# A change to a kernel

A Trainium2 kernel in Tile. Each change is traced through the code before it is run; then its result is given, and at the end why.

## The inputs

The reference program's inputs, by name, type and shape:

~~~text
x: float32 [128, 128, 2048]
itok_B_0_15: int32 [128]
itok_B_8_3872: int32 [128]
L0_cond_weights: float32 [16, 128, 128]
L1_cond_log_dt: float32 [128]
L1_cond_C: float32 [128, 64, 2]
L1_cond_log_A_real: float32 [128, 64]
L1_cond_A_imag: float32 [128, 64]
L1_cond_D: float32 [128]
~~~

## The kernel

This version passes the check below.

~~~python
import math
from contextlib import ExitStack, nullcontext
import concourse.bass as bass
import concourse.tile as tile
from concourse import mybir
from concourse.masks import make_identity
F32 = mybir.dt.float32
FR = mybir.dt.float32r
I32 = mybir.dt.int32
U8 = mybir.dt.uint8
AF = mybir.ActivationFunctionType
ALU = mybir.AluOpType
PSUM = bass.MemoryType.PSUM
DRAM = bass.MemoryType.DRAM
P = 128
NB = 128
T = 2048
SEGS = (4, 4)
NSEG = len(SEGS)
HG = 8
NPIECE = 16
NREP = 32
FILL = (4, 4)
PRIO = 200
PACE = 4
GEN1 = 5
PINS = "av"
SWAP = [k ^ 1 for k in range(32)]
NST = 64
SEG0 = [2 * P * sum(SEGS[:k]) for k in range(NSEG)]
MAGIC = 12582912.0
LOG2E = 1.4426950408889634
LN2_HI = 0.693359375
LN2_LO = -2.12194440e-4
def _inv2pi():
    v = 1.0 / (2.0 * math.pi)
    c1 = math.floor(v * 2**14) / 2**14
    c2 = math.floor((v - c1) * 2**26) / 2**26
    return c1, c2, v - c1 - c2
C1, C2, C3 = _inv2pi()
def _body(ctx, tc, x, cond, lens, w0, log_dt, cmat, log_ar, a_im, dvec, out):
    nc = tc.nc
    H = P
    const = ctx.enter_context(tc.tile_pool(name="const", bufs=1))
    dram = ctx.enter_context(tc.tile_pool(name="dram", bufs=1, space=DRAM))
    ps_y = ctx.enter_context(tc.tile_pool(name="ps_y", bufs=1, space=PSUM))
    ps_u = ctx.enter_context(tc.tile_pool(name="ps_u", bufs=2, space=PSUM))
    ps_a = ctx.enter_context(tc.tile_pool(name="ps_a", bufs=4, space=PSUM))
    xin_pool = ctx.enter_context(tc.tile_pool(name="xin", bufs=3))
    wb_pool = ctx.enter_context(tc.tile_pool(name="wb", bufs=4))
    xt_d = [dram.tile([H, P, n, P], F32, name=f"xt{s}") for s, n in enumerate(2 * m for m in SEGS)]
    kp_d = dram.tile([H, 383], F32, name="kp_d")
    rep_d = [dram.tile([NREP, HG, 383], F32, name=f"rep{g}") for g in range(H // HG)]
    tab_d = dram.tile([H // HG, P, 6, HG * 16], F32, name="tab_d")
    car_d = [dram.tile([H, P, NB], F32, name=f"car{s}") for s in range(NSEG - 1)]
    ident = const.tile([P, P], F32, name="ident")
    make_identity(nc, ident)
    lr = const.tile([P, H], F32, name="lr")
    li = const.tile([P, H], F32, name="li")
    mask = [const.tile([P, 2, m, NB], U8, name=f"mask{s}") for s, m in enumerate(SEGS)]
    gidx = const.tile([1, NB], I32, name="gidx")
    wsb = const.tile([P, 16, P], F32, name="wsb")
    def bcast(src, n):
        return bass.AP(tensor=src.tensor, offset=src.offset, ap=[[0, P], [1, n]])
    pinned = [False]
    picks = []
    def pin(ins):
        return tc.keep_in_program_order(ins) if pinned[0] else ins
    def dma(*args):
        return pin(nc.sync.dma_start(*args))
    def mm(*args, **kw):
        return pin(nc.tensor.matmul(*args, **kw))
    def tr(*args):
        return pin(nc.tensor.transpose(*args))
    def acopy(*args):
        return pina(nc.scalar.copy(*args))
    def vec(op, *args):
        return pinv(getattr(nc.vector, op)(*args))
    def pina(ins):
        return tc.keep_in_program_order(ins) if pinned[0] and "a" in PINS else ins
    def pinv(ins):
        return tc.keep_in_program_order(ins) if pinned[0] and "v" in PINS else ins
    class First:
        def __init__(self, s, pools):
            self.s, self.pools = s, pools
            self.nch = 2 * SEGS[s]
            self.bs = P // self.nch
            self.ng = NB // self.bs
            self.banks = self.nch // 4
            self.xb = 8 // self.nch
            self.n = NB * self.banks
            self.at = 0
            self.fetched = 0
            self.xi, self.wb = {}, {}
            self.stage = None
        def fetch(self):
            s, b0 = self.s, self.fetched * self.xb
            if b0 >= NB:
                return
            assert self.fetched <= (self.at // self.banks) // self.xb + 2
            self.fetched += 1
            ts = self.nch * P
            xi = xin_pool.tile([P, self.xb, ts], F32, tag="xi", name=f"xi{s}_{b0}")
            dma(xi, x[b0 : b0 + self.xb, :, SEG0[s] : SEG0[s] + ts].rearrange("b c t -> c b t"))
            for k in range(self.xb):
                b = b0 + k
                wb = wb_pool.tile([P, P], F32, tag="wb", name=f"wb{s}_{b}")
                with tc.issue_after(picks[-4].ins) if len(picks) >= 4 else nullcontext():
                    at = nc.gpsimd.value_load(gidx[0:1, b : b + 1], min_val=0, max_val=15 * P)
                    picks.append(
                        pin(nc.gpsimd.tensor_copy(wb, wsb.rearrange("p k d -> p (k d)")[:, bass.ds(at, P)]))
                    )
                self.xi[b], self.wb[b] = xi[:, k], wb
        def unit(self, ahead=2):
            b, half = divmod(self.at, self.banks)
            g, bi = divmod(b, self.bs)
            if bi == 0 and half == 0:
                self.stage = self.pools[g % len(self.pools)].tile([P, H, self.nch, self.bs], F32, tag="stage", name=f"stage{self.s}_{g}")
            while self.fetched <= b // self.xb + ahead and self.fetched * self.xb < NB:
                self.fetch()
            ps = ps_a.tile([P, 4, P], F32, tag="aux", name=f"l0_{self.s}_{b}_{half}")
            for k in range(4):
                c = half * 4 + k
                mm(ps[:, k, :], self.xi[b][:, c * P : (c + 1) * P], self.wb[b], start=True, stop=True)
            acopy(self.stage[:, :, half * 4 : half * 4 + 4, bi].rearrange("p d c -> p c d"), ps)
            self.at += 1
            if bi == self.bs - 1 and half == self.banks - 1:
                stores.extend((self.s, g, self.stage, k) for k in range(NPIECE))
    stores = []
    def store():
        if stores:
            s, g, stage, k = stores.pop(0)
            q = H // NPIECE
            hs = slice(k * q, (k + 1) * q)
            dma(
                xt_d[s][hs, :, g, :].rearrange("h t n -> t h n"),
                stage[:, hs].rearrange("p h c b -> p h (c b)"),
            )
    def prep(pool, tabp):
        v = nc.vector
        def small(name, w=NST, dt=F32, tag=None):
            return pool.tile([P, w], dt, tag=tag or name, name=name)
        nc.sync.dma_start(wsb, w0.rearrange("k c d -> c k d"))
        v.tensor_tensor(wsb, wsb, ident[:, None, :].to_broadcast([P, 16, P]), ALU.add)
        nc.sync.dma_start(gidx, cond.rearrange("(o b) -> o b", o=1))
        v.tensor_scalar(gidx, gidx, P, None, ALU.mult)
        yield
        lni = small("ci2", NB, I32)
        nc.sync.dma_start(lni, bcast(lens, NB))
        lnf = small("lnf", NB)
        v.tensor_copy(lnf, lni)
        ti = small("ti", T // P, I32)
        nc.gpsimd.iota(ti, [[P, T // P]], base=0, channel_multiplier=1)
        tf = small("tf", T // P)
        v.tensor_copy(tf, ti)
        for s in range(NSEG):
            for c in range(2 * SEGS[s]):
                k = SEG0[s] // P + c
                v.tensor_scalar(mask[s][:, c % 2, c // 2, :], lnf, tf[:, k : k + 1], None, ALU.is_gt)
        yield
        ldt = small("ldt", 1)
        nc.sync.dma_start(ldt, log_dt.rearrange("(h o) -> h o", o=1))
        cc = small("cc", 2 * NST)
        nc.sync.dma_start(cc, cmat.rearrange("h n r -> h (n r)"))
        la = small("la")
        nc.sync.dma_start(la, log_ar)
        ai = small("ai")
        nc.sync.dma_start(ai, a_im)
        def exp_parts(xv, w, tag):
            n, r, u = (pool.tile([P, 16 * NST], F32, tag="b4", bufs=6, name=f"e{k}_{tag}")[:, :w] for k in range(3))
            v.tensor_scalar(r, xv, -87.0, 88.0, ALU.max, ALU.min)
            v.tensor_scalar(n, r, LOG2E, MAGIC, ALU.mult, ALU.add)
            v.tensor_scalar(n, n, -MAGIC, None, ALU.add)
            v.scalar_tensor_tensor(r, n, -LN2_HI, r, ALU.mult, ALU.add)
            v.scalar_tensor_tensor(r, n, -LN2_LO, r, ALU.mult, ALU.add)
            v.tensor_scalar(u, r, 1.0 / 5040, None, ALU.mult)
            for k in (720, 120, 24, 6, 2):
                v.scalar_tensor_tensor(u, u, 1.0 / k, r, ALU.add, ALU.mult)
            v.scalar_tensor_tensor(r, u, 1.0, r, ALU.add, ALU.mult)
            sc = pool.tile([P, 16 * NST], I32, tag="b4", bufs=6, name=f"i_{tag}")
            v.tensor_scalar(sc[:, :w], n, 127.0, 8388608.0, ALU.add, ALU.mult)
            return r, sc[:, :w].bitcast(F32)
        def rnd(dst, src, grid=1.0):
            v.tensor_scalar(dst, src, MAGIC * grid, None, ALU.add)
            v.tensor_scalar(dst, dst, -MAGIC * grid, None, ALU.add)
        dt = small("dt", 1)
        p_, s_ = exp_parts(ldt, 1, "dt")
        v.scalar_tensor_tensor(dt, p_, 1.0, s_, ALU.add, ALU.mult)
        ea = small("ea")
        p_, s_ = exp_parts(la, NST, "la")
        v.scalar_tensor_tensor(ea, p_, 1.0, s_, ALU.add, ALU.mult)
        re = small("re")
        v.tensor_scalar(re, ea, dt[:, 0:1], -1.0, ALU.mult, ALU.mult)
        th = small("th")
        v.tensor_scalar(th, ai, dt[:, 0:1], None, ALU.mult)
        yield
        th1r = small("th1", NST, FR)
        v.tensor_copy(th1r, th)
        th1 = th1r.bitcast(F32)
        th2 = small("th2")
        v.tensor_sub(th2, th, th1)
        a0 = small("a0")
        a1 = small("a1")
        a2 = small("a2")
        fhi = small("fhi")
        flo = small("flo")
        v.tensor_scalar(a0, th1, C1, None, ALU.mult)
        rnd(a1, a0)
        v.tensor_sub(a0, a0, a1)
        v.tensor_scalar(a1, th2, C1, None, ALU.mult)
        v.scalar_tensor_tensor(a1, th1, C2, a1, ALU.mult, ALU.add)
        v.tensor_scalar(a2, th2, C2, None, ALU.mult)
        v.scalar_tensor_tensor(a2, th, C3, a2, ALU.mult, ALU.add)
        v.tensor_add(fhi, a0, a1)
        rnd(fhi, fhi, 2.0**-12)
        v.tensor_sub(a0, a0, fhi)
        v.tensor_add(a0, a0, a1)
        v.tensor_add(flo, a0, a2)
        yield
        NP9 = 9 * NST
        ang = pool.tile([P, 2, NP9], F32, tag="ang", name="ang")
        g = ang[:, 0, :]
        q = ang[:, 1, :]
        for k in range(9):
            v.tensor_scalar(g[:, k * NST : (k + 1) * NST], fhi, float(2**k), None, ALU.mult)
        rnd(q, g)
        v.tensor_sub(g, g, q)
        for k in range(9):
            gk = g[:, k * NST : (k + 1) * NST]
            v.scalar_tensor_tensor(gk, flo, float(2**k), gk, ALU.mult, ALU.add)
        rnd(q, g)
        v.tensor_sub(g, g, q)
        v.tensor_scalar(q, g, 0.25, None, ALU.add)
        tmp = pool.tile([P, 16 * NST], F32, tag="b4", bufs=6, name="tmp9")[:, :NP9]
        rnd(tmp, q)
        v.tensor_sub(q, q, tmp)
        v.tensor_scalar(ang, ang, 2.0 * math.pi, None, ALU.mult)
        v.tensor_scalar(ang, ang, -3.1415925, 3.1415925, ALU.max, ALU.min)
        yield
        sh = small("sh")
        nc.scalar.activation(sh, g[:, :NST], AF.Sin, scale=0.5)
        nc.scalar.activation(ang, ang, AF.Sin)
        sn, cs = g, q
        rem = pool.tile([P, 16 * NST], F32, tag="b4", bufs=6, name="rem")[:, :NP9]
        for k in range(9):
            v.tensor_scalar(rem[:, k * NST : (k + 1) * NST], re, float(2**k), None, ALU.mult)
        p_, s_ = exp_parts(rem, NP9, "mag")
        er = small("er")
        v.tensor_scalar(a0, s_[:, :NST], -1.0, None, ALU.add)
        v.tensor_mul(a1, p_[:, :NST], s_[:, :NST])
        v.tensor_add(a0, a0, a1)
        v.tensor_mul(a0, a0, cs[:, :NST])
        v.tensor_mul(a1, sh, sh)
        v.scalar_tensor_tensor(er, a1, -2.0, a0, ALU.mult, ALU.add)
        v.scalar_tensor_tensor(rem, p_, 1.0, s_, ALU.add, ALU.mult)
        v.tensor_mul(sn, sn, rem)
        v.tensor_mul(cs, cs, rem)
        yield
        def pw(k):
            return cs[:, k * NST : (k + 1) * NST], sn[:, k * NST : (k + 1) * NST]
        ccv = cc.rearrange("p (n r) -> p n r", r=2)
        c0, c1 = ccv[:, :, 0], ccv[:, :, 1]
        ei = pw(0)[1]
        nr, ni, csr, csi, cpr = (
            small(n, tag=t) for n, t in (("nr", "th"), ("ni", "th2"), ("csr", "flo"), ("csi", "la"), ("cpr", "re"))
        )
        cpi = small("cpi")
        v.tensor_mul(nr, c0, er)
        v.tensor_mul(a0, c1, ei)
        v.tensor_sub(nr, nr, a0)
        v.tensor_mul(ni, c0, ei)
        v.tensor_mul(a0, c1, er)
        v.tensor_add(ni, ni, a0)
        den = small("den", tag="fhi")
        v.tensor_mul(den, ea, ea)
        v.tensor_mul(a0, ai, ai)
        v.tensor_add(den, den, a0)
        v.tensor_mul(csr, ni, ai)
        v.tensor_mul(a0, nr, ea)
        v.tensor_sub(csr, csr, a0)
        v.tensor_mul(csi, ni, ea)
        v.tensor_mul(a0, nr, ai)
        v.tensor_add(csi, csi, a0)
        v.tensor_scalar(csi, csi, -1.0, None, ALU.mult)
        v.reciprocal(a1, den)
        v.tensor_mul(csr, csr, a1)
        v.tensor_mul(csi, csi, a1)
        yield
        def cmul(o_r, o_i, x_r, x_i, y_r, y_i, t):
            v.tensor_mul(o_r, x_r, y_r)
            v.tensor_mul(t, x_i, y_i)
            v.tensor_sub(o_r, o_r, t)
            v.tensor_mul(o_i, x_r, y_i)
            v.tensor_mul(t, x_i, y_r)
            v.tensor_add(o_i, o_i, t)
        l1r, l1i = pw(0)
        cmul(cpr, cpi, csr, csi, l1r, l1i, a0)
        gr, gi, hr, hi, zr, zi = (pool.tile([P, 16, NST], F32, tag="b4", bufs=6, name=f"pw{k}") for k in range(6))
        def scratch():
            return pool.tile([P, 8, NST], F32, tag="t2", name="ctmp")
        def cmul16(o, x, y):
            y = [a[:, None, :].to_broadcast([P, 8, NST]) for a in y]
            ctmp = scratch()
            for k in range(2):
                c = slice(8 * k, 8 * k + 8)
                cmul(o[0][:, c], o[1][:, c], x[0][:, c], x[1][:, c], *y, ctmp)
        def powers(o_r, o_i, k0):
            ctmp = scratch()
            v.memset(o_r[:, 0, :], 1.0)
            v.memset(o_i[:, 0, :], 0.0)
            b_r, b_i = pw(k0)
            v.tensor_copy(o_r[:, 1, :], b_r)
            v.tensor_copy(o_i[:, 1, :], b_i)
            for lev in range(1, 4):
                n = 2**lev
                b_r, b_i = (a[:, None, :].to_broadcast([P, n, NST]) for a in pw(k0 + lev))
                cmul(o_r[:, n : 2 * n, :], o_i[:, n : 2 * n, :], o_r[:, :n, :], o_i[:, :n, :],
                     b_r, b_i, ctmp[:, :n, :])
        powers(gr, gi, 0)
        yield
        powers(hr, hi, 4)
        yield
        def emit_table(idx, rows, name):
            tab = tabp.tile([P, H, 16], F32, tag="tab", name=f"tab_{name}")
            for qd in range(4):
                asm = pool.tile([P, 4, NST, 2], F32, tag="t2", name=f"asm_{name}_{qd}")
                for r, (src, f) in enumerate(rows):
                    v.tensor_scalar(asm[:, :, :, r], src[:, qd * 4 : qd * 4 + 4, :], f, None, ALU.mult)
                pt = ps_y.tile([P, 4, H], F32, tag=f"y{qd % 2}", name=f"pt_{name}_{qd}")
                for k in range(4):
                    nc.tensor.transpose(pt[:, k, :], asm[:, k].rearrange("p n r -> p (n r)"), ident)
                nc.scalar.copy(tab[:, :, qd * 4 : qd * 4 + 4].rearrange("p h k -> p k h"), pt)
                yield tab
            if idx is not None:
                nc.sync.dma_start(
                    tab_d[:, :, idx, :].rearrange("g p n -> p g n"),
                    tab.rearrange("p (g h) k -> p g (h k)", h=HG),
                )
        def run_table(holder, *args):
            for tab in emit_table(*args):
                holder[0] = tab
                yield
        hold = [None]
        yield from run_table(hold, 4, ((hr, 2.0), (hi, -2.0)), "a1c")
        a1c = hold[0]
        cmul16((zr, zi), (gr, gi), (csr, csi))
        yield
        yield from run_table(hold, None, ((zr, 1.0), (zi, 1.0)), "cg")
        cg = hold[0]
        zt = pool.tile([P, 127], F32, tag="zt", name="zt")
        v.memset(zt, 0.0)
        nc.sync.dma_start(kp_d[:, 0:127], zt)
        d1 = pool.tile([1, H], F32, tag="d1", name="d1")
        nc.sync.dma_start(d1, dvec.rearrange("(o h) -> o h", o=1))
        v.tensor_scalar(d1, d1, 1.0, None, ALU.add)
        for q4 in range(4):
            kp = ps_u.tile([16, 32, 16], F32, tag="u", name=f"kp{q4}")
            hq = slice(q4 * 32, q4 * 32 + 32)
            for k in range(32):
                h = q4 * 32 + k
                nc.tensor.matmul(kp[:, k, :], a1c[:, h, :], cg[:, h, :], start=True, stop=True)
            ksb = pool.tile([16, 32, 16], F32, tag="t2", name=f"ksb{q4}")
            nc.scalar.copy(ksb, kp)
            v.tensor_add(ksb[0:1, :, 0], ksb[0:1, :, 0], d1[:, hq])
            nc.sync.dma_start(kp_d[hq, 127:383].rearrange("h (i j) -> i h j", j=16), ksb)
            yield
        cmul16((zr, zi), (hr, hi), (cpr, cpi))
        yield
        yield from run_table(hold, 0, ((gr, 1.0), (gr, 1.0)), "gr")
        yield from run_table(hold, 1, ((gi, 1.0), (gi, 1.0)), "gi")
        yield from run_table(hold, 2, ((zr, 1.0), (zi, 1.0)), "a1b")
        yield from run_table(hold, 3, ((zi, -1.0), (zr, 1.0)), "a2b")
        yield from run_table(hold, 5, ((hi, -2.0), (hr, -2.0)), "a2c")
        asm = pool.tile([P, 4, NST, 2], F32, tag="t2", name="asm_l")
        b_r, b_i = pw(8)
        for r in range(2):
            v.tensor_copy(asm[:, 0, :, r], b_r)
            v.tensor_scalar(asm[:, 1, :, r], b_i, 2.0 * r - 1.0, None, ALU.mult)
        pt = ps_y.tile([P, 4, H], F32, tag="y0", name="pt_l")
        for k in range(2):
            nc.tensor.transpose(pt[:, k, :], asm[:, k].rearrange("p n r -> p (n r)"), ident)
        nc.scalar.copy(lr, pt[:, 0, :])
        nc.scalar.copy(li, pt[:, 1, :])
        yield
    stage_pool = ctx.enter_context(tc.tile_pool(name="stage", bufs=1))
    with ExitStack() as st:
        stage_pool0 = st.enter_context(tc.tile_pool(name="stage0", bufs=1))
        prep_pool = st.enter_context(tc.tile_pool(name="prep", bufs=1))
        tab_pool = st.enter_context(tc.tile_pool(name="tabp", bufs=2))
        gen = prep(prep_pool, tab_pool)
        next(gen)
        first = First(0, (stage_pool0, stage_pool))
        done = False
        for k in range(first.n):
            first.unit()
            store()
            if k % PACE == 0 and not done and next(gen, 0) == 0:
                done = True
        for _ in gen:
            pass
        for _ in range(2):
            store()
    with ExitStack() as st:
        xs_pool = st.enter_context(tc.tile_pool(name="xs", bufs=3))
        s_pool = st.enter_context(tc.tile_pool(name="st", bufs=2))
        xr_pool = st.enter_context(tc.tile_pool(name="xr", bufs=3))
        o_pool = st.enter_context(tc.tile_pool(name="o", bufs=2))
        w_pool = st.enter_context(tc.tile_pool(name="wts", bufs=2))
        g_pool = st.enter_context(tc.tile_pool(name="gen", bufs=1))
        units = [(s, h) for s in range(NSEG) for h in range(H)]
        U = {}
        def w_load(s, h0):
            if s == 0 and h0 % HG == 0:
                dma(
                    rep_d[h0 // HG],
                    bass.AP(tensor=kp_d[0:1, 0:1].tensor, offset=kp_d[h0 : h0 + 1, 0:1].offset,
                            ap=[[0, NREP], [383, HG], [1, 383]]),
                )
            if h0 % HG == 0:
                tabs = w_pool.tile([P, 6, HG, 16], F32, tag="tabs", name=f"tabs{s}_{h0}")
                dma(tabs.rearrange("p a h k -> p a (h k)"), tab_d[h0 // HG])
                U["tabs"] = tabs
            traw = g_pool.tile([P, 2, 256], F32, tag="traw", bufs=2, name=f"traw{s}_{h0}")
            for q in range(0, P, NREP):
                r0 = rep_d[h0 // HG][0:1, h0 % HG : h0 % HG + 1, 127 - q : 128 - q]
                dma(
                    traw[q : q + NREP],
                    bass.AP(tensor=r0.tensor, offset=r0.offset, ap=[[HG * 383 - 1, NREP], [383, 2], [1, 256]]),
                )
            U[(s, h0, "l")] = (U["tabs"], traw)
        def w_gen(s, h0):
            tabs, traw = U[(s, h0, "l")]
            k0 = h0 % HG
            tmp = g_pool.tile([P, 2, 16, 16], F32, tag="gtmp", name=f"gtmp{s}_{h0}")
            d3 = [P, 16, 16]
            made = []
            for a1, a2, rev, name in ((2, 3, True, "bt"), (4, 5, False, "cr")):
                o = g_pool.tile([P, 2, 16, 16], F32, tag=name, name=f"{name}{s}_{h0}")
                made.append(o)
                if name == "cr":
                    U[(s, h0, "g")] = (traw, *made)
                for k in range(2):
                    x1, x2, g1, g2 = (tabs[:, i, k0 + k, :] for i in (a1, a2, 0, 1))
                    if rev:
                        x1, x2, g1, g2 = (a[:, ::-1] for a in (x1, x2, g1, g2))
                    i1, i2 = (a[:, :, None].to_broadcast(d3) for a in (x1, x2))
                    j1, j2 = (a[:, None, :].to_broadcast(d3) for a in (g1, g2))
                    yield pin(nc.gpsimd.tensor_tensor(o[:, k], i1, j1, ALU.mult))
                    yield pin(nc.gpsimd.tensor_tensor(tmp[:, k], i2, j2, ALU.mult))
                yield pin(nc.gpsimd.tensor_tensor(o, o, tmp, ALU.add))
        gens = []
        def gen_some(k):
            while gens and k > 0:
                if next(gens[0], None) is None:
                    gens.pop(0)
                else:
                    k -= 1
        def w_parts(s, h0, name, shape, src):
            hi = w_pool.tile(shape, FR, tag=name + "h", name=f"{name}h{s}_{h0}")
            acopy(hi, src)
            lo = w_pool.tile(shape, FR, tag=name + "l", name=f"{name}l{s}_{h0}")
            for k in range(2):
                w = U.setdefault((s, h0 + k, "w"), {})
                w[name + "h"], w[name + "l"] = hi[:, k], lo[:, k]
            return lambda: vec("tensor_sub", lo, src, hi.bitcast(F32))
        def w_split_b(s, h0):
            bt = U[(s, h0, "g")][1]
            pb = ps_a.tile([P, 2, 2, P], F32, tag="aux", name=f"pb{s}_{h0}")
            for k in range(2):
                for half in range(2):
                    tr(pb[:, k, half, :], bt[:, k, half * 8 : half * 8 + 8, :].rearrange("p i j -> p (i j)"), ident)
            los.append(w_parts(s, h0, "b", [P, 2, 2, P], pb))
        def w_split_tc(s, h0):
            traw, bt, cr = U.pop((s, h0, "g"))
            U.pop((s, h0, "l"))
            los.append(w_parts(s, h0, "t", [P, 2, 256], traw))
            los.append(w_parts(s, h0, "c", [P, 2, 256], cr.rearrange("p h i j -> p h (i j)")))
        los = []
        def w_split_lo():
            while los:
                los.pop(0)()
        def load(u):
            s, h = u
            nch = 2 * SEGS[s]
            xr = xr_pool.tile([P, nch, P], F32, tag="xr", name=f"xr{s}_{h}")
            dma(xr, xt_d[s][h])
            U[(*u, "xr")] = xr
        def carry_load(u):
            s, h = u
            sr = s_pool.tile([P, SEGS[s], NB], F32, tag="sr", bufs=3, name=f"sr{s}_{h}")
            if s > 0:
                dma(sr[:, 0, :], car_d[s - 1][h])
            U[(*u, "sr")] = sr
        def split(u):
            s, h = u
            m = SEGS[s]
            bs = P // (2 * m)
            xr = U.pop((*u, "xr")).rearrange("p g (c r b) -> p g c r b", r=2, b=bs)
            xp = xs_pool.tile([P, 2, m, NB], F32, tag="xp", bufs=4, name=f"xp{s}_{h}")
            for r in range(2):
                acopy(
                    xp[:, r].rearrange("p c (g b) -> p c g b", b=bs),
                    xr[:, :, :, r, :].rearrange("p g c b -> p c g b"),
                )
            xh = xs_pool.tile([P, 2, m * NB], FR, tag="xh", name=f"xh{s}_{h}")
            for r in range(2):
                acopy(xh[:, r], xp[:, r].rearrange("p c b -> p (c b)"))
            U[(*u, "x")] = (xp, xh)
        def split_lo(u):
            s, h = u
            xp, xh = U[(*u, "x")]
            xl = xs_pool.tile([P, 2, SEGS[s] * NB], FR, tag="xl", name=f"xl{s}_{h}")
            for r in range(2):
                vec("tensor_sub", xl[:, r], xp[:, r].rearrange("p c b -> p (c b)"), xh[:, r].bitcast(F32))
            U[(*u, "x")] = (xp, xh, xl)
        def bmm(u):
            w = U[(*u, "w")]
            xp, xh, xl = U[(*u, "x")]
            pu = ps_u.tile([P, SEGS[u[0]], NB], F32, tag="u", name=f"u{u[0]}_{u[1]}")
            puf = pu.rearrange("p c b -> p (c b)")
            ops = [(w["bh"], xh), (w["bh"], xl), (w["bl"], xh)]
            k = 0
            for r in range(2):
                for a, b in ops:
                    mm(puf, a[:, r, :], b[:, r, :], start=k == 0, stop=k == 5, skip_group_check=True)
                    k += 1
            U[(*u, "u")] = pu
        def chain(u, k):
            s, h = u
            last = k == SEGS[s] - 1
            if k >= SEGS[s] or (last and s == NSEG - 1):
                return
            pu, sr = U[(*u, "u")], U[(*u, "sr")]
            dst = sr[:, k + 1, :] if not last else s_pool.tile([P, NB], F32, tag="co", bufs=3, name=f"co{s}_{h}")
            with tc.high_priority(offset=PRIO):
                if s == 0 and k == 0:
                    acopy(dst, pu[:, k, :])
                else:
                    sw = s_pool.tile([P, NB], F32, tag="sw", name=f"sw{s}_{h}_{k}")
                    vec("stream_shuffle", sw, sr[:, k, :], SWAP)
                    vec("scalar_tensor_tensor", dst, sr[:, k, :], lr[:, h : h + 1], pu[:, k, :], ALU.mult, ALU.add)
                    vec("scalar_tensor_tensor", dst, sw, li[:, h : h + 1], dst, ALU.mult, ALU.add)
            if last:
                U[(*u, "co")] = dst
        def carry_store(u):
            s, h = u
            co = U.pop((*u, "co"), None)
            if co is not None:
                dma(car_d[s][h], co)
        def ssplit(u):
            s, h = u
            m = SEGS[s]
            sr = U[(*u, "sr")]
            k0 = 1 if s == 0 else 0
            sh = s_pool.tile([P, m, NB], FR, tag="sh", name=f"sh{s}_{h}")
            sl = s_pool.tile([P, m, NB], FR, tag="sl", name=f"sl{s}_{h}")
            acopy(sh[:, k0:], sr[:, k0:])
            pin(nc.gpsimd.tensor_sub(sl[:, k0:], sr[:, k0:], sh[:, k0:].bitcast(F32)))
            U[(*u, "s")] = (sh, sl, k0)
        def tmm(u, part):
            w = U[(*u, "w")]
            xp, xh, xl = U[(*u, "x")]
            if part == 0:
                U[(*u, "y")] = tuple(
                    ps_y.tile([P, SEGS[u[0]], NB], F32, tag=f"y{r}", name=f"y{r}_{u[0]}_{u[1]}") for r in range(2)
                )
            dst, c, r, start = ((0, 0, 0, True), (1, 1, 0, True), (1, 0, 1, False))[part]
            d = U[(*u, "y")][dst].rearrange("p c b -> p (c b)")
            for k, (a, b) in enumerate(((w["th"], xh), (w["th"], xl), (w["tl"], xh))):
                mm(d, a[:, c * P : (c + 1) * P], b[:, r, :], start=start and k == 0, stop=False, skip_group_check=True)
        def cmm(u, par):
            w = U[(*u, "w")]
            sh, sl, k0 = U[(*u, "s")]
            d = U[(*u, "y")][par][:, k0:].rearrange("p c b -> p (c b)")
            for k, (a, b) in enumerate(((w["ch"], sh), (w["ch"], sl), (w["cl"], sh))):
                mm(d, a[:, par * P : (par + 1) * P], b[:, k0:].rearrange("p c b -> p (c b)"),
                   start=False, stop=k == 2, skip_group_check=True)
        def merge(u, par):
            xp = U[(*u, "x")][0]
            vec("copy_predicated", xp[:, par], mask[u[0]][:, par], U[(*u, "y")][par])
        def outz(u, part):
            s, h = u
            nch = 2 * SEGS[s]
            if part >= nch // 2:
                return
            xp = U[(*u, "x")][0]
            if part == 0:
                U[(*u, "o")] = o_pool.tile([P, nch, P], F32, tag="o", name=f"o{s}_{h}")
            if part % 2 == 0:
                U[(*u, "z")] = ps_a.tile([P, 4, P], F32, tag="aux", name=f"z{s}_{h}_{part}")
            o, z = U[(*u, "o")], U[(*u, "z")]
            for k in range(2):
                c = 2 * part + k
                tr(z[:, c % 4, :], xp[:, c % 2, c // 2, :], ident)
            if part % 2 == 1:
                acopy(o[:, part * 2 - 2 : part * 2 + 2, :], z)
        def out_store(u):
            s, h = u
            o = U[(*u, "o")]
            dma(out[:, h, SEG0[s] : SEG0[s] + 2 * P * SEGS[s]], o.rearrange("p c t -> p (c t)"))
            for key in ("w", "x", "u", "sr", "s", "y", "o", "z"):
                U.pop((*u, key), None)
        n = len(units)
        def at(i, f, *args):
            if 0 <= i < n:
                f(units[i], *args)
        def pair(i, f):
            if 0 <= i < n and units[i][1] % 2 == 0:
                f(*units[i])
        pinned[0] = True
        for i in (0, 2):
            pair(i, w_load)
        gens.append(w_gen(0, 0))
        gen_some(99)
        for i in range(4):
            at(i, load)
        for i in range(2):
            at(i, carry_load)
            at(i, split)
            at(i, split_lo)
        pair(0, w_split_b)
        pair(0, w_split_tc)
        w_split_lo()
        pair(4, w_load)
        gens.append(w_gen(0, 2))
        gen_some(99)
        at(0, bmm)
        for k in range(4):
            at(0, chain, k)
        at(0, ssplit)
        first = None
        for i, u in enumerate(units):
            s, h = u
            if h == 0 and s + 1 < NSEG:
                first = First(s + 1, (stage_pool,))
                period = (H - 8) // first.ng
            todo = 0
            if first is not None:
                g, ph = divmod(h, period)
                if g < first.ng:
                    nf = FILL[s]
                    np_ = period - nf
                    if ph < np_:
                        want = NPIECE - (NPIECE * (ph + 1)) // np_
                        while len(stores) > want:
                            store()
                        if ph == np_ - 1:
                            while first.fetched * first.xb < min(NB, first.at // first.banks + 3 * first.xb):
                                first.fetch()
                    else:
                        ph -= np_
                        todo = (32 * (ph + 1)) // nf - (32 * ph) // nf
                else:
                    store()
                    store()
            else:
                store()
                store()
            def l0(left):
                nonlocal todo
                want = (todo_all * left) // 7
                while todo > want:
                    first.unit()
                    todo -= 1
            todo_all = todo
            at(i + 4, load)
            at(i - 1, carry_store)
            at(i - 2, out_store)
            at(i + 2, carry_load)
            at(i - 1, merge, 0)
            at(i - 1, merge, 1)
            at(i + 2, split)
            at(i + 1, bmm)
            for k in range(4):
                at(i + 1, chain, k)
            at(i + 2, split_lo)
            l0(6)
            at(i, tmm, 0)
            at(i - 1, outz, 0)
            l0(5)
            pair(i + 2, w_split_b)
            pair(i + 4, lambda *u: gens.append(w_gen(*u)))
            gen_some(GEN1)
            at(i, tmm, 1)
            at(i - 1, outz, 1)
            l0(4)
            at(i, tmm, 2)
            at(i + 1, ssplit)
            at(i - 1, outz, 2)
            pair(i + 2, w_split_tc)
            w_split_lo()
            pair(i + 6, w_load)
            l0(3)
            at(i, cmm, 0)
            at(i - 1, outz, 3)
            l0(2)
            at(i, cmm, 1)
            gen_some(5 - GEN1)
            l0(1)
            l0(0)
            if h == H - 1 and first is not None:
                assert first.at == first.n
                first = None
        at(n - 1, merge, 0)
        at(n - 1, merge, 1)
        for part in range(4):
            at(n - 1, outz, part)
        at(n - 2, out_store)
        at(n - 1, out_store)
_INS = ["x", "itok_B_0_15", "itok_B_8_3872", "L0_cond_weights", "L1_cond_log_dt", "L1_cond_C",
        "L1_cond_log_A_real", "L1_cond_A_imag", "L1_cond_D"]
def kernel(**inputs):
    import numpy as np
    import concourse.bacc as bacc
    from concourse.bass_utils import run_bass_kernel_spmd
    nc = bacc.Bacc("TRN2", target_bir_lowering=False, num_devices=1)
    arrays, args = {}, []
    for name in _INS:
        a = np.ascontiguousarray(inputs[name])
        arrays[f"in_{name}"] = a
        args.append(nc.dram_tensor(f"in_{name}", a.shape, mybir.dt.from_np(a.dtype), kind="ExternalInput").ap())
    args.append(nc.dram_tensor("out_0", (NB, P, T), F32, kind="ExternalOutput").ap())
    with ExitStack() as es:
        tc = es.enter_context(tile.TileContext(nc))
        with ExitStack() as ctx:
            _body(ctx, tc, *args)
    r = run_bass_kernel_spmd(nc, [arrays], core_ids=[0])
    return r.results[0]["out_0"]
~~~

## The check

Each version is built for the chip and then run in the instruction-level simulator with its race detector on. The run must end, and the outputs must be finite and agree with the reference within bounds. A version can fail by a data race, a semaphore race, a deadlock, NaN or inf, wrong values, a read of memory that it has not written, or a refusal by the build. The simulator fills memory that was never written with NaN and refuses most reads of bytes that still belong to an earlier tile. Tile gives a tile its slot at its first write; tiles of one tag take their slots in the order in which the code first writes them, while other ready work may be reordered; a deadlock over slots is found when the kernel is built. The race detector takes semaphore waits and drains, with what follows from them, as order. Queue order serves between TensorE's matmuls and transposes, except in the row-tile case below; on another engine it does not order a compute instruction's write after an earlier compute instruction's read, whatever the distance. It also counts as data races, when nothing orders them, two engines on one PSUM bank and 32-partition quadrant, reads included; two matmuls from different row tiles of one tiling mode into one bank and quadrant; and two Pool instructions in which different Q7 cores both read or both write the same 16 partitions, the cores being counted from each operand's start partition. A wait on an engine's compute instruction covers its earlier compute instructions. Most reads of SBUF or PSUM bytes last written under another tensor's name are refused, padding included.

## Change 1, to the kernel above

~~~diff
--- before.py
+++ after.py
@@ -477,8 +477,8 @@
             los.append(w_parts(s, h0, "c", [P, 2, 256], cr.rearrange("p h i j -> p h (i j)")))
         los = []
         def w_split_lo():
-            while los:
-                los.pop(0)()
+            if los:
+                return los.pop(0)()
         def load(u):
             s, h = u
             nch = 2 * SEGS[s]
@@ -491,7 +491,7 @@
             if s > 0:
                 dma(sr[:, 0, :], car_d[s - 1][h])
             U[(*u, "sr")] = sr
-        def split(u):
+        def split_x(u):
             s, h = u
             m = SEGS[s]
             bs = P // (2 * m)
@@ -502,7 +502,11 @@
                     xp[:, r].rearrange("p c (g b) -> p c g b", b=bs),
                     xr[:, :, :, r, :].rearrange("p g c b -> p c g b"),
                 )
-            xh = xs_pool.tile([P, 2, m * NB], FR, tag="xh", name=f"xh{s}_{h}")
+            U[(*u, "x")] = xp
+        def split_h(u):
+            s, h = u
+            xp = U[(*u, "x")]
+            xh = xs_pool.tile([P, 2, SEGS[s] * NB], FR, tag="xh", name=f"xh{s}_{h}")
             for r in range(2):
                 acopy(xh[:, r], xp[:, r].rearrange("p c b -> p (c b)"))
             U[(*u, "x")] = (xp, xh)
@@ -510,9 +514,9 @@
             s, h = u
             xp, xh = U[(*u, "x")]
             xl = xs_pool.tile([P, 2, SEGS[s] * NB], FR, tag="xl", name=f"xl{s}_{h}")
+            U[(*u, "x")] = (xp, xh, xl)
             for r in range(2):
-                vec("tensor_sub", xl[:, r], xp[:, r].rearrange("p c b -> p (c b)"), xh[:, r].bitcast(F32))
-            U[(*u, "x")] = (xp, xh, xl)
+                yield vec("tensor_sub", xl[:, r], xp[:, r].rearrange("p c b -> p (c b)"), xh[:, r].bitcast(F32))
         def bmm(u):
             w = U[(*u, "w")]
             xp, xh, xl = U[(*u, "x")]
@@ -525,21 +529,22 @@
                     mm(puf, a[:, r, :], b[:, r, :], start=k == 0, stop=k == 5, skip_group_check=True)
                     k += 1
             U[(*u, "u")] = pu
-        def chain(u, k):
+        def chain(u, k, fill=lambda: None):
             s, h = u
             last = k == SEGS[s] - 1
             if k >= SEGS[s] or (last and s == NSEG - 1):
                 return
             pu, sr = U[(*u, "u")], U[(*u, "sr")]
             dst = sr[:, k + 1, :] if not last else s_pool.tile([P, NB], F32, tag="co", bufs=3, name=f"co{s}_{h}")
-            with tc.high_priority(offset=PRIO):
-                if s == 0 and k == 0:
-                    acopy(dst, pu[:, k, :])
-                else:
-                    sw = s_pool.tile([P, NB], F32, tag="sw", name=f"sw{s}_{h}_{k}")
-                    vec("stream_shuffle", sw, sr[:, k, :], SWAP)
-                    vec("scalar_tensor_tensor", dst, sr[:, k, :], lr[:, h : h + 1], pu[:, k, :], ALU.mult, ALU.add)
-                    vec("scalar_tensor_tensor", dst, sw, li[:, h : h + 1], dst, ALU.mult, ALU.add)
+            if s == 0 and k == 0:
+                acopy(dst, pu[:, k, :])
+            else:
+                sw = s_pool.tile([P, NB], F32, tag="sw", name=f"sw{s}_{h}_{k}")
+                vec("stream_shuffle", sw, sr[:, k, :], SWAP)
+                vec("scalar_tensor_tensor", dst, sr[:, k, :], lr[:, h : h + 1], pu[:, k, :], ALU.mult, ALU.add)
+                fill()
+                vec("scalar_tensor_tensor", dst, sw, li[:, h : h + 1], dst, ALU.mult, ALU.add)
+                fill()
             if last:
                 U[(*u, "co")] = dst
         def carry_store(u):
@@ -614,13 +619,17 @@
         gen_some(99)
         for i in range(4):
             at(i, load)
+        for i in range(3):
+            at(i, carry_load)
+            at(i, split_x)
+            at(i, split_h)
         for i in range(2):
-            at(i, carry_load)
-            at(i, split)
-            at(i, split_lo)
+            for _ in split_lo(units[i]):
+                pass
         pair(0, w_split_b)
         pair(0, w_split_tc)
-        w_split_lo()
+        for _ in range(3):
+            w_split_lo()
         pair(4, w_load)
         gens.append(w_gen(0, 2))
         gen_some(99)
@@ -666,33 +675,45 @@
             at(i + 4, load)
             at(i - 1, carry_store)
             at(i - 2, out_store)
-            at(i + 2, carry_load)
-            at(i - 1, merge, 0)
+            at(i + 3, carry_load)
             at(i - 1, merge, 1)
-            at(i + 2, split)
             at(i + 1, bmm)
-            for k in range(4):
-                at(i + 1, chain, k)
-            at(i + 2, split_lo)
+            xlo = split_lo(units[i + 2]) if i + 2 < n else iter(())
+            def lo_x():
+                next(xlo, None)
+            def lo_w():
+                w_split_lo()
             l0(6)
+            at(i + 1, chain, 0, lo_w if h % 2 else lambda: None)
+            while h % 2 and los:
+                lo_w()
             at(i, tmm, 0)
             at(i - 1, outz, 0)
             l0(5)
             pair(i + 2, w_split_b)
             pair(i + 4, lambda *u: gens.append(w_gen(*u)))
             gen_some(GEN1)
+            at(i + 1, chain, 1, lo_x)
+            for _ in xlo:
+                pass
             at(i, tmm, 1)
             at(i - 1, outz, 1)
             l0(4)
+            pair(i + 2, w_split_tc)
+            pair(i + 5, w_load)
             at(i, tmm, 2)
-            at(i + 1, ssplit)
             at(i - 1, outz, 2)
-            pair(i + 2, w_split_tc)
-            w_split_lo()
-            pair(i + 6, w_load)
             l0(3)
+            if h % 2 == 0:
+                lo_w()
+            at(i + 1, chain, 2)
             at(i, cmm, 0)
             at(i - 1, outz, 3)
+            at(i + 1, chain, 3)
+            at(i, merge, 0)
+            at(i + 3, split_x)
+            at(i + 1, ssplit)
+            at(i + 3, split_h)
             l0(2)
             at(i, cmm, 1)
             gen_some(5 - GEN1)
@@ -701,7 +722,6 @@
             if h == H - 1 and first is not None:
                 assert first.at == first.n
                 first = None
-        at(n - 1, merge, 0)
         at(n - 1, merge, 1)
         for part in range(4):
             at(n - 1, outz, part)
~~~

### Trace

1. Hunks, in order.
- `w_split_lo` pops one entry of `los` per call instead of all.
- `split` becomes `split_x` (writes `xp`, 4 slots) and `split_h` (writes `xh`, 3 slots).
- `split_lo` becomes a generator over two subtractions into `xl` (3 slots).
- `chain` gains `fill` and loses `tc.high_priority`.
- The prologue splits units 0, 1, 2, runs `split_lo` for 0 and 1, and pops three `los`.
- In the loop, `carry_load` moves to i+3, `merge(.,0)` to unit i, the chain steps are spread out, `w_load` becomes `pair(i + 5, ...)`, and `split_x`/`split_h` act on i+3.
- The tail loses `merge(n-1, 0)`.
No shape, pool or bufs count changes, so no space sum is needed.

2. `los`. Does any lo weight arrive after its reader? At even i, `w_split_b(i+2)` appends b, and `w_split_tc(i+2)` appends t and c. `if h % 2 == 0: lo_w()` pops b in the same trip. At odd i+1, `bmm` of unit i+2 reads `w["bl"]`, already written. In that trip, t and c are popped through the two fills of `chain(.,0,lo_w)` when s=1. When s=0, chain 0 is only an `acopy` with no fill, and `while h % 2 and los` drains them. `tmm(i+2)` comes in trip i+2. The prologue appends three and pops three. At i=254, `pair(256)` does nothing and `los` is empty, so the call returns None. Closed.

3. `traw` (bufs=2) and `cr` (bufs=1) are now read later by those subtractions. Is a slot requested before its reader is in program order? Prologue: traw0 and traw2 are loaded, the three pops finish traw0, then `pair(4, w_load)` takes its slot. Trip 0 reads traw2 by `acopy`; trip 1 does its lo subtraction after `l0(6)`, and only later `pair(i + 5, w_load)` loads traw6. That load would have been stuck at trip 0 under the old i+6. For `cr`: `gen_some(GEN1)` in even trip i runs five Pool operations, all on `bt` and `gtmp`. The sixth, the first write of the new `cr`, is in trip i+1 after the while loop that emits the c subtraction. `bt` is overwritten after the transposes of `w_split_b`, emitted just before. Closed. `w_gen(6)` at trip 2 reads `U[(0,6,"l")]`, set at trip 1; `w_gen(4)` at trip 0 uses the prologue's. Tabs for h=8 load at trip 3, and the older tabs are captured in the "l" entries.

4. PSUM tag `aux` (4 slots). `pb` stays held until `lo_w` after `l0(3)`. With `todo_all` = 8, between `pb` and its release come one tile from `l0(4)`, one z tile from `outz(.,2)` and one from `l0(3)`: three more, so four in all; z0 has been emptied by the copy in `outz(.,1)`. Each l0 tile is freed by an ACT copy emitted right after its matmuls. The subtraction waits for chain 1 and the xl work, all emitted earlier. No cycle. The lo subtraction reads `hi`, so its read of `pb` on VectorE follows ScalarE's read of the same bank. Closed.

5. `xp`, `xh`, `xl`. Trip i writes xp(i+3), taking the slot of xp(i-1). The last reader of xp(i-1) is `outz(i-1, 3)`, emitted a few lines before. xh(i+3) takes xh(i)'s slot; xh(i) is last read by `tmm(i, 2)`, also before, and `cmm` reads only `sh`/`sl`. xl(i+2) takes xl(i-1)'s slot, last read by tmm in trip i-1. First trip: xp 0,1,2 then 3; xh3 waits for `tmm(0,2)`. Closed.

6. Generator state. `U[(*u, "x")]` is set to the triple only at the first `next`. Trip i reaches it through `lo_x` or `for _ in xlo`, which also drains both halves. `bmm` of unit i+2 is in trip i+1. Trip 0 has units 0 and 1 done by the prologue and `split_h(2)` done, so the unpack `xp, xh` holds. At i=253 `split_lo(units[255])` is made; at 254 and later `iter(())`. Closed.

7. `xr` (3 slots). Trip i loads i+4; units up to i+2 are already split, so two are live. In the prologue the fourth load needs xr0's slot, released by `split_x(0)`; that copy sits on ScalarE and waits only for load 0. No cycle.

8. `sr` (3 slots) at the segment change. For s=0, `carry_load` writes nothing and the first write is chain 0; for s=1 the DMA is the first write, three trips early. Code order of first writes: trip 125: sr128, sr126; trip 126: sr129, sr127; trip 127: sr130; trip 128: sr131. Can one of these lack a slot? With slots holding 123, 124, 125, all past their `ssplit` at trip 125: sr128 takes 123's, sr126 takes 124's, sr129 takes 125's. sr127 needs 126's, whose `ssplit(126)` was at trip 125. sr130 takes 127's, whose ssplit was at trip 126. sr131 takes 128's, whose ssplit was at trip 127. Every release is earlier in program order. Steady state: sr(i+3) takes sr(i), ssplit in trip i-1. `car_d[0][0]` is stored at trip 1 and read at trip 125. Closed.

9. `chain` in pieces. chain 0 to 3 run in order within trip i, and `ssplit(i+1)` follows chain 3, so `sr[:, 3]` (chain 2) is present. `bmm(i+2)` uses the other `u` slot. Between the two `scalar_tensor_tensor` on `dst`, the fill writes only `xl` or a lo weight. The same-engine read of `dst` needs a semaphore, since the Trainium skill's VectorE page says DRAIN does not make it safe; the access is still recorded per tile, so a wait is drawn. `sh` and `sl` (2 slots): ssplit(i+1) precedes `cmm(i, 1)` but takes the slots of unit i-1, not i. `co` has at most two live tiles of three.

10. `merge(i, 0)` now runs in trip i. y0 is written by `tmm(i,0)` and `cmm(i,0)`, both before it; `cmm(i,1)` writes y1, another bank. xp[:,0] is overwritten after `split_h(i)` and `split_lo(i)`, which reach it through the matmuls that read `xh`/`xl`. `tmm(i+1,0)` reuses y0 after it, and y1 (first write in `tmm(i+1,1)`) comes after `merge(i,1)` at the start of trip i+1. For i=255 merge 0 is in the loop and merge 1 in the tail: each once. Merging once only matters for `outz`, which runs after both. Closed.

11. Removing `high_priority` touches only priorities; the copies and vector operations are pinned to program order by `PINS = "av"`, matmuls and DMAs by `pin`. Loads at i+4, stores and `First` keep their places in data terms; `out_store(i-2)` pops only keys of unit i-2.

12. Weighing: no step left a fault. The riskiest new access is the late read of `cr` and `traw` by the deferred subtractions, closed by `while h % 2 and los:` standing before both `gen_some` and `pair(i + 5, w_load)`. Next is the `sr` order at trips 125 to 128, which always finds a free slot. The forecast is a pass.

Verdict before the run: it passes the check (chance of passing: 88 in 100).

### Result

The version passed the check.

## Why change 1 passed

A near version deadlocked:

~~~text
DeadlockException: Deadlock detected!
Tile traw0_18_5593 (needed by I-5594, InstDMACopy from kernel.py::70) is waiting for a slot of tag 'traw' of pool 'gen' (bufs=2); all of that tag's slots are held by traw0_14_5056, traw0_16_5278.
Tile cr0_16_5751 (needed by I-5752, InstTensorTensor from kernel.py::448) is waiting for a slot of tag 'cr' of pool 'gen' (bufs=1); all of that tag's slots are held by cr0_14_5374.
Tile wb1_12_5784 (needed by I-5794, InstTensorCopy from kernel.py::111) is waiting for a slot of tag 'wb' of pool 'wb' (bufs=4); all of that tag's slots are held by wb1_10_5699, wb1_11_5734, wb1_8_5606, wb1_9_5655.
[cut]
~~~

From that version to this one (the hunks that bear on the fault; 3 others are left out):

~~~diff
--- before.py
+++ after.py
@@ -670,17 +676,16 @@
             at(i - 1, carry_store)
             at(i - 2, out_store)
-            at(i + 2, carry_load)
+            at(i + 3, carry_load)
             at(i - 1, merge, 1)
-            at(i + 2, split)
             at(i + 1, bmm)
             xlo = split_lo(units[i + 2]) if i + 2 < n else iter(())
-            budget = [3 + h % 2]
-            def fill():
-                if budget[0] == 0:
-                    return None
-                budget[0] -= 1
-                return next(xlo, None) or w_split_lo()
+            def lo_x():
+                next(xlo, None)
+            def lo_w():
+                w_split_lo()
             l0(6)
-            at(i + 1, chain, 0, fill)
+            at(i + 1, chain, 0, lo_w if h % 2 else lambda: None)
+            while h % 2 and los:
+                lo_w()
             at(i, tmm, 0)
             at(i - 1, outz, 0)
@@ -689,21 +694,25 @@
             pair(i + 4, lambda *u: gens.append(w_gen(*u)))
             gen_some(GEN1)
-            at(i + 1, chain, 1, fill)
+            at(i + 1, chain, 1, lo_x)
+            for _ in xlo:
+                pass
             at(i, tmm, 1)
             at(i - 1, outz, 1)
             l0(4)
             pair(i + 2, w_split_tc)
-            pair(i + 6, w_load)
+            pair(i + 5, w_load)
             at(i, tmm, 2)
             at(i - 1, outz, 2)
             l0(3)
-            at(i + 1, chain, 2, fill)
+            if h % 2 == 0:
+                lo_w()
+            at(i + 1, chain, 2)
             at(i, cmm, 0)
             at(i - 1, outz, 3)
-            at(i + 1, chain, 3, fill)
-            while fill() is not None:
-                pass
+            at(i + 1, chain, 3)
             at(i, merge, 0)
+            at(i + 3, split_x)
             at(i + 1, ssplit)
+            at(i + 3, split_h)
             l0(2)
             at(i, cmm, 1)
~~~

The easiest break is the `traw` tag, with two slots and a deferred lo subtraction. Here the fills of chain 0 (in segment 1) and `while h % 2 and los:` emit the loop's t and c subtractions in the odd trip, and only later `pair(i + 5, w_load)` issues the next load. At trip 13, unit 14's subtractions come before the load of traw0_18 and before the first write of cr0_16.

The near version issued `pair(i + 6, w_load)` at trip 12, while traw0_14's t subtraction waited for a `fill` in trip 13. The message names exactly that: traw0_18 waits on traw0_14 and traw0_16. The rest of the cycle is read from the code and is likely, since the message is cut. DMAs are pinned in order, so the fetch of block 8 queues behind traw0_18. Trip 13's `l0(6)` matmul and its `acopy` need that block, and the `acopy` of `chain(14, 0)` follows them on ScalarE. Unit 14's later chain steps, and so the t subtraction, wait for it. cr0_16 waits on the c subtraction in the same stalled stream.

The rule, from the message and the check, is that a tag's slot must be released without needing work pinned behind the waiter. The kernel before the change drained `los` just before `pair(i + 6, w_load)`.

On a chip. No chip run of this version is shown, and a pass in the simulator leaves that open.

The trace in hindsight. The forecast was right. Step 3 decided it: it found that the t and c subtractions precede both `pair(i + 5, w_load)` and the new `cr`. One sentence there is false: "That load would have been stuck at trip 0 under the old i+6". The near version used i+6 with deferred subtractions and got past traw6; its stuck load is traw0_18, issued at trip 12. Fill work starts at trip 11, so no fetched block was needed in trip 1 behind the load. The other steps recount correctly, including step 4's three tiles after `pb` and step 8's slots at trips 125 to 128. The pass settles the slot doubts of steps 4, 5, 7 and 8 in the build only. No step rested on a left-out line.

To carry over. When a deferred last read holds a slot of a small tag, check that the next load into that tag is issued after that read, and trace what is pinned behind the load on its queue in the trips where fill work also fetches.
